# A change to a kernel

A Trainium2 kernel in raw Bass for eight cores. Each change is traced through the code before it is run; then its result is given, and at the end why.

## The inputs

From the reference program:

~~~python
kernel_name = 'mk_sandwich_d2_jaxref_r8_2bdd86'
~~~

The reference program's inputs, by name, type and shape, before any split over the cores:

~~~text
L0_attn_x: float32 [8, 512, 128]
L0_attn_Wq: float32 [128, 128]
L0_attn_gq: float32 [128]
L0_attn_bq: float32 [128]
L0_attn_Wk: float32 [128, 128]
L0_attn_gk: float32 [128]
L0_attn_bk: float32 [128]
L0_attn_Wv: float32 [128, 128]
L0_attn_gv: float32 [128]
L0_attn_bv: float32 [128]
L0_attn_Wp: float32 [128, 128]
L0_attn_bp: float32 [128]
L0_ffn_gate_w: float32 [16, 128]
L0_ffn_w1: float32 [16, 64, 128]
L0_ffn_w2: float32 [16, 128, 64]
L0_ffn_sfc1: float32 [256, 128]
L0_ffn_sfc2: float32 [256, 128]
L0_ffn_sfc3: float32 [128, 256]
L1_attn_W_Q: float32 [128, 128]
L1_attn_W_K: float32 [128, 128]
L1_attn_W_V: float32 [128, 128]
L1_attn_W_K_prime: float32 [128, 128]
L1_attn_W_O: float32 [128, 128]
L1_attn_alpha: float32 []
L1_ffn_wqkv: float32 [2, 128, 1536]
L1_ffn_q_scale: float32 [2, 64]
L1_ffn_k_scale: float32 [2, 64]
L1_ffn_wo: float32 [2, 512, 128]
L1_ffn_ln_g: float32 [2, 128]
L1_ffn_ln_b: float32 [2, 128]
L1_ffn_w1: float32 [2, 128, 682]
L1_ffn_b1: float32 [2, 682]
L1_ffn_w2: float32 [2, 341, 128]
L1_ffn_b2: float32 [2, 128]
~~~

## The kernel

This version passes the check below. Parts that the changes do not touch are left out, as marked.

~~~python
from contextlib import ExitStack
import numpy as np
import concourse.bass as bass
from concourse import mybir
ALU = mybir.AluOpType
ACT = mybir.ActivationFunctionType
AX = mybir.AxisListType
F32 = mybir.dt.float32
F32R = mybir.dt.float32r
BF16 = mybir.dt.bfloat16
U32 = mybir.dt.uint32
P = 128
B, N, D = 8, 512, 128
T = N // P
TILES = B * T
REST = TILES - T
CHUNKS = 4
CHUNK = REST // CHUNKS
EPS = 1e-5
NEG = -1e30
EXPERTS, HID_E, SHARED = 16, 64, 256
UNITS = SHARED // P + EXPERTS * HID_E // P
HEADS, HD = 16, 8
G = HEADS // 4
LAYERS, LH, LD = 2, 8, 64
INNER = LH * LD
PAIRS = LH // 2
BACK = 64
HID_F = 341
FF = [(0, 128), (128, 128), (256, HID_F - 256)]
def build(nc, x, wl0, gb, bp, gate, ew_a, ew_u, ew_d, wl1, alpha, wqkv, qks, wo, lngb, fw1, fb1, fw2, fb2,
          c_mat, c_sel, c_band, c_small, c_rot, out):
    ctx = ExitStack()
    with ctx:
        def sb(name, shape, dt=F32):
            return ctx.enter_context(nc.sbuf_tensor(name, shape, dt))
        def signal(name):
            return ctx.enter_context(nc.semaphore(name))
        ps = ctx.enter_context(nc.psum_tensor("ps", [P, 8, 512], F32))
        arena = ctx.enter_context(nc.sbuf_tensor("arena", [P, 8192], F32))
        arena2 = ctx.enter_context(nc.sbuf_tensor("arena2", [P, TILES * (D + 1)], F32))
        def part(start, *dims, arena=arena):
            names = "abcdef"[:len(dims)]
            size = int(np.prod(dims))
            flat = arena[:, start:start + size]
            if len(dims) == 1:
                return flat
            return flat.rearrange(f"p ({' '.join(names)}) -> p {' '.join(names)}", **dict(zip(names, dims)))
# ... lines 49 to 74 left out
        small = sb("small", [P, 81])
        half_neg = small[:, 0:16]
        iota = small[:, 16:32]
        one_at_hd, zero = small[:, 48:80], small[:, 80:81]
# ... lines 79 to 93 left out
        sig = part(2048, 3, N, arena=arena2)
        x_in = sb("x_in", [P, T, D])
        xa = sb("xa", [P, T, D])
        xb = sb("xb", [P, T, D])
        xc = xa
        o_rows = sb("o_rows", [P, T, D])
        xn = sb("xn", [P, T, D])
        xT = sb("xT", [P, N])
        hT = sb("hT", [P, N])
        y = x_in
        ln_st = sb("ln_st", [P, T, 6])
        ln_mv = sb("ln_mv", [P, T, 2])
        ln_ve = sb("ln_ve", [P, T])
        ln_rs = sb("ln_rs", [P, T])
        ln_nm = sb("ln_nm", [P, T])
        logit = sb("logit", [P, T, EXPERTS])
        top_v = sb("top_v", [P, T, 8])
        top_i = sb("top_i", [P, T, 8], U32)
        top_if = sb("top_if", [P, T, 2])
        top_d = sb("top_d", [P, T])
        top_w = sb("top_w", [P, 2, T])
        disp = sb("disp", [P, 4, T, EXPERTS])
        disp_p = sb("disp_p", [P, T, 3 * EXPERTS], BF16)
        disp_T = sb("disp_T", [3 * EXPERTS, N], BF16)
        act_h = sb("act_h", [P, 2, N])
        hid = sb("hid", [P, 2, N])
        cov = hid[:, 1, 0:D + 1]
        vv, vvw = hid[:, 0, 0:D], hid[:, 0, D:2 * D]
        rnd = sb("rnd", [P, 2, N], F32R)
        kz = sb("kz", [P, 2, 2, 4, N], F32R)
        q_max = sb("q_max", [P, 2, N], F32R)
# ... lines 125 to 132 left out
        o_nrm = sb("o_nrm", [P, 2, T * 4, HD])
        att = o_rows
        sq = part(0, 2, INNER)
        ssq = sb("ssq", [P, 2, LH])
# ... lines 137 to 144 left out
        v_loc = part(5120, T, INNER)
        rows_of = (y, o_rows, y)
        scratch = sb("scratch", [P, 1])
        half_st = sb("half_st", [P, 2, 2, 6])
# ... lines 149 to 181 left out
        s_var = signal("s_var")
        s_rstd = signal("s_rstd")
        s_rows = signal("s_rows")
# ... lines 185 to 188 left out
        a_var = signal("a_var")
        a_rstd = signal("a_rstd")
        a_rows = signal("a_rows")
# ... lines 192 to 262 left out
        FIRST_LOADS = [(mats[:], c_mat), (w0[:], wl0)]
        LOADS = {
# ... lines 265 to 272 left out
        FIRST_LOADED = 16 * len(FIRST_LOADS)
        LOADED = {use: 16 * len(loads) for use, loads in LOADS.items()}
        block = ctx.enter_context(nc.Block())
        STEPS = 2 * G
        STEP = 8
        EXP_AFTER = STEP + 4
        EXPS = STEP * STEPS
        BODIES = EXPS + EXP_AFTER + 5
        PROJECT_IN = {}
        for g in range(1, G):
            PROJECT_IN |= {16 * g - 13: 3 * g, 16 * g - 6: 3 * g + 1, 16 * g + 1: 3 * g + 2}
        ALL_SIX = -(-2 * (EXPS - EXP_AFTER) // 3) * 3
        def exp_bank(m):
            return m % 3 if m < ALL_SIX else (m - ALL_SIX) % 6
        KINDS = (1, 0, 2)
        def proj_bank(i):
            return i if i < 3 else 7
        ALL_PAIRS = T * PAIRS
        LAG = 2
        PROJECT = -2 * PAIRS + 2 - LAG
        TURN = PROJECT + 5
        OUTPUT = PAIRS + LAG + 1
        HALF_START = (2 * PAIRS + LAG + 2, 4 * PAIRS + LAG + 2)
        HALF_FF = (HALF_START[0] + 2, HALF_START[1] + 2)
        LEAD, LATE = 1 - PROJECT, -3
        LAST = HALF_FF[1] + 6
        LAYER_SLOTS = 29
        FIRST_PROBS = {max(0, PAIRS * t + TURN + 1 - LAG): t for t in range(T)}
        H2 = N // 2
        sum_bank, up_bank = (0, 7), (1, 3)
        def timetable():
            return [(l, s - l * LAYER_SLOTS) for s in range(-LEAD, (LAYERS - 1) * LAYER_SLOTS + LAST)
                    for l in range(LAYERS) if -LEAD <= s - l * LAYER_SLOTS < LAST]
        HALF_DONE = (HALF_FF[0] + 3, HALF_FF[1] + 4)
        def half_norm_no(l, h):
            return 5 + 2 * l + (h if l + 1 < LAYERS else 2 * h)
        def tile_in(n, first):
            t, r = divmod(n - first, PAIRS)
            return t if r == 0 and 0 <= t < T else None
        def wo_bank(t):
            return 1 if t < 2 else 7
        def turn_no(l, what, h):
            if what:
                return 5 + 4 * l + (2 if l + 1 < LAYERS else 1) * h
            return 3 + h if l == 0 else 2 + 4 * l + 2 * h
        def tiles_before(k):
            return T * (k - 1) if k <= 2 else 2 * T + 2 * (k - 3)
        def chunk_no(l, h, c):
            return 6 * l + 3 * h + c
        @block.sync
        def _(sp):
            def place_shifts(s):
                g, a = divmod(s, 2)
                sp.wait_ge(s_mT, s + 1)
                sp.wait_ge(s_qexp[a], 16 * (g + 1))
                sp.dma_start(q_exp[24 + a:P:32, a, :].bitcast(F32), mxT[:, a, :].bitcast(F32)).then_inc(s_shift[a], 16)
            def fill_keys(s):
                g, a = divmod(s, 2)
                sp.wait_ge(s_part, 3 * g + 1 + 2 * a)
                if g >= 2:
                    sp.wait_ge(s_exp, 2 * STEP * (s - 3))
                for j in range(4):
                    r = slice(32 * j, 32 * j + 32)
                    sp.dma_start(kz[r, g % 2, a, j, :].bitcast(F32), kk[r, a, :].bitcast(F32)).then_inc(s_fill[a], 16)
            def copy_queries(s):
                g, a = divmod(s, 2)
                if g >= 1:
                    sp.wait_ge(s_exp, 2 * STEP * (s - 1))
                sp.dma_start(q_exp[:, a, :].bitcast(F32), q_max[:, g % 2, :].bitcast(F32)).then_inc(s_qexp[a], 16)
            def store_out():
                for h in range(2):
                    half = slice(2 * h, 2 * h + 2)
                    sp.wait_ge(s_final, h + 1)
                    sp.dma_start(out_rows[:, half, :], xc[:, half, :]).then_inc(s_out, 16)
            sp.dma_start(x_in[:, :, :], x[:, 0:T, :]).then_inc(p_own, 16)
            for c in range(CHUNKS):
                r = slice(c * CHUNK, (c + 1) * CHUNK)
                sp.dma_start(x_rest[:, r, :], x[:, T + c * CHUNK:T + (c + 1) * CHUNK, :]).then_inc(p_rest[c], 16)
            for use, loads in LOADS.items():
                for dst, src in loads:
                    sp.dma_start(dst, src).then_inc(s_w[use], 16)
            fill_keys(0)
            for g in range(G):
# ... lines 356 to 365 left out
        def _(pool):
            pool.memset(xn_all[:, :, D:D + 1], 1.0).then_inc(p_one, 1)
            pool.wait_ge(s_small, 16)
            pool.wait_ge(p_var, 1)
            pool.tensor_tensor(ln_rs[:, :], ln_ve[:, :], half_neg[:, 0:T], ALU.pow).then_inc(p_rstd, 1)
            for c in range(CHUNKS):
                r = slice(c * CHUNK, (c + 1) * CHUNK)
                pool.wait_ge(p_var, c + 2)
                pool.tensor_tensor(r_rs[:, r], r_ve[:, r], half_neg[:, 0:CHUNK], ALU.pow)
                pool.drain()
                pool.tensor_tensor(r_nm[:, r], r_mv[:, r, 0], r_rs[:, r], ALU.mult)
                pool.drain()
                pool.tensor_scalar(r_nm[:, r], r_nm[:, r], -1.0, None, ALU.mult).then_inc(p_rstd, 1)
            pool.wait_ge(n_var, 1)
            pool.tensor_tensor(bn[:, 1, :], bn[:, 0, :], half_neg[:, 0:3], ALU.pow).then_inc(n_rstd, 1)
            pool.wait_ge(s_w["moe"], LOADED["moe"])
            pool.wait_ge(s_w0, FIRST_LOADED)
            pool.tensor_copy(ident_bf[:, :], ident)
            pool.tensor_copy(sel[:, :, :], sel_f[:, :, :]).then_inc(c_moe, 1)
            for k in range(1, 3):
                pool.wait_ge(a_var, k)
                pool.tensor_tensor(ln_rs[:, :], ln_ve[:, :], half_neg[:, 0:T], ALU.pow).then_inc(a_rstd, 1)
            pool.wait_ge(s_w["staged"], LOADED["staged"])
            pool.wait_ge(s_disp, 1)
            pool.memset(kz[:, :, :, :, :].bitcast(F32), 0.0)
            pool.memset(l_p[:, :, :], 0.0)
            pool.memset(waug[:, :, :, :, :, :], 0.0)
            pool.drain()
            pool.memset(hT[64:P, 0:1], 0.0)
            pool.drain().then_inc(s_zero, 1)
            for i in range(3):
                for r in range(3):
                    pool.tensor_copy(waug[:, i, :, :, r, :],
                                     w1_in[:, i, :].rearrange("p (g j d) -> p g j d", g=G, d=HD))
            pool.tensor_scalar(alpha_sb[:, 1:2], alpha_sb[:, 0:1], -1.0, 1.0, ALU.mult, ALU.add)
            pool.drain().then_inc(c_heads, 1)
            def rstd(k, m=T):
                pool.wait_ge(s_var, k)
                pool.tensor_tensor(ln_rs[:, 0:m], ln_ve[:, 0:m], half_neg[:, 0:m], ALU.pow).then_inc(s_rstd, 1)
            pool.tensor_tensor(v_aug[:, :, :, :].rearrange("p t h c -> p (t h) c"),
                               one_at_hd.unsqueeze(1).to_broadcast([P, T * HEADS, 32]),
                               zero.unsqueeze(2).to_broadcast([P, T * HEADS, 32]), ALU.add).then_inc(s_vone, 1)
            zero_b = zero.to_broadcast([P, LH // 2 * N])
            pool.tensor_tensor(q_bd[:, LH // 2:LH, :].rearrange("p h n -> p (h n)"), zero_b, zero_b, ALU.add)
            rstd(1)
            rstd(2)
            pool.tensor_copy(band[:, :, :], band_f[:, :, :])
            H = LD // 2
            for l in range(LAYERS):
                for i in range(2):
                    sc = qks_sb[:, l, i, :].unsqueeze(1).to_broadcast([P, T, LD])
                    pool.tensor_tensor(rot[:, l, 2 * i, :, :], rot_in[:, 2 * i, :, :], sc, ALU.mult)
                    for a in range(2):
                        pool.tensor_tensor(rot[:, l, 2 * i + 1, :, a * H:(a + 1) * H],
                                           rot_in[:, 2 * i + 1, :, a * H:(a + 1) * H],
                                           qks_sb[:, l, i, (1 - a) * H:(2 - a) * H].unsqueeze(1)
                                           .to_broadcast([P, T, H]), ALU.mult)
            pool.drain().then_inc(c_local, 1)
            pool.wait_ge(s_pv, 4 * STEPS)
            pool.tensor_tensor(q_bd[:, 0:LH // 2, :].rearrange("p h n -> p (h n)"), zero_b, zero_b, ALU.add)\
                .then_inc(s_qzero, 1)
            rstd(3)
            rstd(4)
            def inverse_norms(l, t, c):
                pool.wait_ge(l_ss, l * T + t + 1)
                pool.tensor_tensor(rn[:, t, c, :], ssq[:, c, :], half_neg[:, 0:LH], ALU.pow)\
                    .then_inc((l_rnq, l_rnk)[c], 1)
            def q_rows(l, t):
                i = l * T + t + 1
                pool.wait_ge(l_qprod, i)
                if i >= 2:
                    pool.wait_ge(l_qps, i - 1)
                pool.tensor_tensor(qk_rows[:, 0, :], rq[:, 0, :], rq[:, 1, :], ALU.add).then_inc(l_qrow, 1)
            def norm_probs(l, n):
                t, a = divmod(n, PAIRS)
                lo = P if t == 0 else BACK
                r = slice(2 * a, 2 * a + 2)
                pool.wait_ge(l_r, l * ALL_PAIRS + n + 1)
                pool.tensor_tensor(l_p[:, r, lo:2 * P], l_p[:, r, lo:2 * P],
                                   l_rec[:, r].unsqueeze(2).to_broadcast([P, 2, 2 * P - lo]), ALU.mult)\
                    .then_inc(l_pn, 1)
            for l, n in timetable():
# ... lines 448 to 458 left out
                if n in HALF_START:
                    rstd(half_norm_no(l, HALF_START.index(n)), 2)
                if l == LAYERS - 1 and n in HALF_DONE:
                    rstd(half_norm_no(l, HALF_DONE.index(n)) + 1, 2)
        @block.scalar
        def _(act):
            act.dma_start(small[:], c_small).then_inc(s_small, 16)
            for dst, src in FIRST_LOADS:
                act.dma_start(dst, src).then_inc(s_w0, 16)
            act.wait_ge(s_small, 16)
            act.activation(scratch[:, :], zero, ACT.Sigmoid)
# ... lines 470 to 486 left out
            act.copy(vvw[:, :], ps[:, 4, P:2 * P]).then_inc(s_vvw, 1)
            def columns(k, dst):
                act.wait_ge(s_turned, k)
                act.copy(dst, ps[:, 0, :]).then_inc(s_cols, 1)
            act.wait_ge(a_turned, 2)
            act.copy(xT[:, :], ps[:, 0, :]).then_inc(a_cols, 1)
# ... lines 493 to 504 left out
            def rounded(i):
                act.wait_ge(s_proj, i + 1)
                if i >= 2:
                    act.wait_ge(s_part, i - 1)
                act.activation(rnd[:, i % 2, :], ps[:, proj_bank(i), :], ACT.Identity,
                               bias=(0.0, k_one, kp_one)[KINDS[i % 3]]).then_inc(s_rnd, 1)
            def shifts(s):
                act.wait_ge(s_mps, s + 1)
                if s >= 2:
                    act.wait_ge(s_shift[s % 2], 16 * (s // 2))
                act.copy(mxT[:, s % 2, :], ps[0:4, 7, :]).then_inc(s_mT, 1)
            def exps(e):
                w, jp = divmod(e, 2)
                if jp == 0 and w >= 2:
                    act.wait_ge(s_pv, w - 1)
                for i in range(2):
                    m = 2 * e + i
                    act.wait_ge(s_sps, m + 1)
                    act.activation(prob[:, w % 2, 2 * jp + i, :], ps[:, exp_bank(m), :], ACT.Exp,
                                   scale=HD ** -0.5).then_inc(s_exp, 1)
# ... lines 525 to 548 left out
            def columns_late(l, h):
                act.wait_ge(s_turned, turn_no(l, 0, h))
                act.copy(hT[0:64, H2 * h:H2 * h + H2], ps[0:64, sum_bank[h], H2:N])
                w = H2 - h
                act.copy(hT[64:P, H2 * h + 1:H2 * h + 1 + w], ps[64:P, sum_bank[h], H2:H2 + w])\
                    .then_inc(s_cols, 1)
            def normed_columns(l, h):
                act.wait_ge(s_turned, turn_no(l, 1, h))
                act.activation(xT[:, H2 * h:H2 * h + H2], ps[:, sum_bank[h], 0:H2], ACT.Identity,
                               bias=lngb_sb[:, l, 1:2], scale=lngb_sb[:, l, 0:1]).then_inc(s_cols, 1)
            def gelu(l, h, c):
                i, m = chunk_no(l, h, c), FF[c][1]
                act.wait_ge(f_up, i + 1)
                if i >= 2:
                    act.wait_ge(f_hid, i - 1)
                act.activation(act_h[0:m, i % 2, 0:H2], ps[0:m, up_bank[h] + c % 2, 0:H2], ACT.Gelu,
                               bias=fb1_sb[0:m, l, 1, c:c + 1]).then_inc(f_act, 1)
            def squares(l, t):
                i = l * T + t + 1
                if i >= 2:
                    act.wait_ge(l_ss, i - 1)
                for j, c in enumerate((1, 0)):
                    act.wait_ge(l_qkv, 3 * (i - 1) + j + 1)
                    act.activation(sq[:, c, :], ps[:, c, :], ACT.Square).then_inc(l_sq, 1)
            def values(l, t):
                i = l * T + t + 1
                act.wait_ge(l_qkv, 3 * i)
                act.copy(v_loc[:, t, :], ps[:, 2, :]).then_inc(l_v, 1)
            def turned_k(l, t):
                act.wait_ge(l_kps, l * T + t + 1)
                act.copy(kT[:, :, t * P:(t + 1) * P], ps[:, 5, :].rearrange("p (a n) -> p a n", a=PAIRS))\
                    .then_inc(l_kT, 1)
            def turned_q(l, t):
                act.wait_ge(l_qps, l * T + t + 1)
                for e in range(2):
                    r = slice(64 * e, 64 * e + 64)
                    last = act.copy(q_bd[r, e:LH:2, t * P:(t + 1) * P],
                                    ps[r, 6, :].rearrange("p (a n) -> p a n", a=PAIRS))
                last.then_inc(l_qT, 1)
            def turned_probs(l, n):
                k = l * ALL_PAIRS + n + 1
                act.wait_ge(l_pps, k)
                if n >= 2:
                    act.wait_ge(l_pv, k - 2)
                act.copy(l_pT[:, n % 2, :, :, :].rearrange("p e k n -> p (e k n)"), ps[:, 5 + n % 2, :])\
                    .then_inc(l_pT_in, 1)
            def exps(l, n):
                t, a = divmod(n, PAIRS)
                k = l * ALL_PAIRS + n + 1
                lo = P if t == 0 else BACK
                act.wait_ge(l_max, k)
                if t >= 1:
# ... lines 601 to 607 left out
            def heads_out(l, t):
                act.wait_ge(l_pv, l * ALL_PAIRS + PAIRS * (t + 1))
                act.copy(l_oT[:, :, :].rearrange("p a n -> p (a n)"), ps[:, 7, :]).then_inc(l_o, 1)
# ... lines 611 to 644 left out
                if n == HALF_FF[1] + 3 and l + 1 < LAYERS:
                    act.activation(scratch[:, :], zero, ACT.Exp)
        @block.vector
        def _(dve):
            H = LD // 2
            def moments(src, var):
                for t in range(T):
                    dve.bn_stats(ln_st[:, t, :], src[:, t, :])
                dve.drain()
                for t in range(T):
                    dve.bn_aggr(ln_mv[:, t, :], ln_st[:, t, :])
                dve.drain()
                dve.tensor_scalar(ln_ve[:, :], ln_mv[:, :, 1], EPS, None, ALU.add).then_inc(var, 1)
            def normed(src, dst, rows=None):
                for t in range(T):
                    tile = dve.tensor_scalar(dst[:, t, :], src[:, t, :], ln_mv[:, t, 0:1], ln_rs[:, t:t + 1],
                                             ALU.subtract, ALU.mult)
                    if rows:
                        tile.then_inc(rows, 1)
                dve.drain()
            def residual(src, x_old, shifted, x_new, var):
                for t in range(T):
                    dve.scalar_tensor_tensor(shifted[:, t, :], src[:, t, :], ln_rs[:, t:t + 1], x_old[:, t, :],
                                             ALU.mult, ALU.add)
                dve.tensor_tensor(ln_nm[:, :], ln_mv[:, :, 0], ln_rs[:, :], ALU.mult)
                dve.drain()
                moments(shifted, var)
                for t in range(T):
                    dve.tensor_scalar(x_new[:, t, :], shifted[:, t, :], ln_nm[:, t:t + 1], None, ALU.subtract)
            dve.wait_ge(p_own, 16)
            moments(x_in, p_var)
            def rest_stats(c):
                r = slice(c * CHUNK, (c + 1) * CHUNK)
                dve.wait_ge(p_rest[c], 16)
                for t in range(c * CHUNK, (c + 1) * CHUNK):
                    dve.bn_stats(r_st[:, t, :], x_rest[:, t, :])
                dve.drain()
                for t in range(c * CHUNK, (c + 1) * CHUNK):
                    dve.bn_aggr(r_mv[:, t, :], r_st[:, t, :])
                dve.drain()
                dve.tensor_scalar(r_ve[:, r], r_mv[:, r, 1], EPS, None, ALU.add).then_inc(p_var, 1)
            dve.wait_ge(p_rstd, 1)
            for t in range(T):
                dve.tensor_scalar(xn_all[:, t, 0:D], x_in[:, t, :], ln_mv[:, t, 0:1], ln_rs[:, t:t + 1],
                                  ALU.subtract, ALU.mult).then_inc(p_rows, 1)
            for c in range(CHUNKS):
                rest_stats(c)
            dve.wait_ge(p_rstd, CHUNKS + 1)
            for t in range((CHUNKS - 1) * CHUNK, REST):
                dve.tensor_scalar(xn_all[:, T + t, 0:D], x_rest[:, t, :], r_rs[:, t:t + 1], r_nm[:, t:t + 1],
                                  ALU.mult, ALU.add).then_inc(p_last, 1)
            dve.wait_ge(s_w["norm"], LOADED["norm"])
            dve.tensor_scalar(bn[:, 4, :], gb_sb[:, 1:6:2], 4.0, -4.0, ALU.mult, ALU.add)
            dve.wait_ge(p_wcov, 1)
            dve.tensor_tensor(wcov[:, :, :], ps[:, 5, 0:3 * D].rearrange("p (i d) -> p i d", i=3), w0[:, 0:3, :],
                              ALU.mult).then_inc(p_prod, 1)
            dve.tensor_copy(h_mean[:, :], ps[:, 6, 0:3])
            dve.drain()
            dve.tensor_tensor(h_sq[:, :], h_mean[:, :], h_mean[:, :], ALU.mult)
            dve.drain()
            dve.wait_ge(p_diag, 1)
            dve.tensor_tensor(bn[:, 0, :], ps[:, 7, 0:3], h_sq[:, :], ALU.subtract)
            dve.drain()
            dve.tensor_scalar(bn[:, 0, :], bn[:, 0, :], 0.0, EPS, ALU.max, ALU.add).then_inc(n_var, 1)
            dve.wait_ge(n_rstd, 1)
            dve.scalar_tensor_tensor(bn[:, 2, :], bn[:, 1, :], 4.0, gb_sb[:, 0:6:2], ALU.mult, ALU.mult)
            dve.drain()
            dve.tensor_tensor(bn[:, 0, :], bn[:, 2, :], h_mean[:, :], ALU.mult)
            dve.drain()
            dve.tensor_tensor(bn[:, 3, :], bn[:, 4, :], bn[:, 0, :], ALU.subtract).then_inc(n_aff, 1)
            dve.wait_ge(s_vvps, 1)
            dve.tensor_tensor(vv[:, :], ps[:, 4, 0:P], blocks, ALU.mult).then_inc(s_vv, 1)
            dve.wait_ge(s_sig, 3)
            dve.tensor_tensor(sig[:, 0, :], sig[:, 0, :], sig[:, 1, :], ALU.mult).then_inc(s_qk, 1)
            dve.wait_ge(s_oput, 1)
            dve.tensor_tensor(xb[:, :, :], ps[:, 3, :].rearrange("p (t d) -> p t d", t=T),
                              bp_sb[:, :].unsqueeze(1).to_broadcast([P, T, D]), ALU.add)
            dve.drain()
            moments(xb, a_var)
            dve.wait_ge(a_rstd, 1)
            residual(xb, x_in, xb, xa, a_var)
            dve.wait_ge(a_rstd, 2)
            normed(xb, xn, a_rows)
            def rows_ready(tiles):
                dve.drain().then_inc(s_rows, tiles)
            def residual_norm(k, src, x_old, x_new, dst):
                moments(src, s_var)
                dve.wait_ge(s_rstd, k)
                residual(src, x_old, o_rows, x_new, s_var)
                dve.wait_ge(s_rstd, k + 1)
                normed(o_rows, dst, s_rows)
            dve.wait_ge(s_logit, 1)
            dve.tensor_copy(logit[:, :, :], ps[:, 6, 0:T * EXPERTS].rearrange("p (t e) -> p t e", t=T))
            dve.drain()
            for t in range(T):
                dve.max(top_v[:, t, :], logit[:, t, :])
            dve.drain()
            dve.tensor_tensor(top_d[:, :], top_v[:, :, 1], top_v[:, :, 0], ALU.subtract).then_inc(s_top, 1)
            for t in range(T):
                dve.max_index(top_i[:, t, :], top_v[:, t, :], logit[:, t, :])
            dve.drain()
            dve.tensor_copy(top_if[:, :, :], top_i[:, :, 0:2])
            dve.drain()
            iota_b = iota.unsqueeze(1).to_broadcast([P, T, EXPERTS])
            for i in range(2):
                dve.tensor_tensor(disp[:, i, :, :], iota_b,
# ... lines 751 to 753 left out
            for i in range(2):
                dve.tensor_tensor(disp[:, 2 + i, :, :], disp[:, i, :, :],
                                  top_w[:, i, :].unsqueeze(2).to_broadcast([P, T, EXPERTS]), ALU.mult)
            dve.drain()
            dve.tensor_tensor(disp[:, 0, :, :], disp[:, 2, :, :], disp[:, 3, :, :], ALU.add)
            dve.drain()
            E = EXPERTS
            dve.tensor_copy(disp_p[:, :, 0:E], disp[:, 0, :, :])
            dve.drain()
            dve.tensor_tensor(disp[:, 1, :, :], disp[:, 0, :, :], disp_p[:, :, 0:E], ALU.subtract)
            dve.drain()
            dve.tensor_copy(disp_p[:, :, E:2 * E], disp[:, 1, :, :])
            dve.drain()
            dve.tensor_tensor(disp_p[:, :, 2 * E:3 * E], disp[:, 1, :, :], disp_p[:, :, E:2 * E], ALU.subtract)\
                .then_inc(s_disp, 1)
            for n in range(UNITS):
                dve.wait_ge(s_silu, n + 1)
                if n >= 2:
                    dve.wait_ge(s_down, n - 1)
                dve.tensor_tensor(hid[:, n % 2, :], ps[:, 3 + n % 2, :], act_h[:, n % 2, :], ALU.mult)\
                    .then_inc(s_hid, 1)
            dve.wait_ge(s_down, UNITS)
            residual_norm(1, ps[:, 7, :].rearrange("p (t d) -> p t d", t=T), xa, xb, xn)
            def parts(i):
                g, kind = i // 3, KINDS[i % 3]
                dve.wait_ge(s_rnd, i + 1)
                if kind == 0 and g >= 2:
                    for a in range(2):
                        dve.wait_ge(s_qexp[a], 16 * (g - 1))
                if kind and g >= 1:
                    dve.wait_ge(s_fill[kind - 1], 64 * g)
                dst = q_max[:, g % 2, :] if kind == 0 else kk[:, kind - 1, :]
                dve.scalar_tensor_tensor(dst, rnd[:, i % 2, :], (q_low, k_low, kp_low)[kind],
                                         ps[:, proj_bank(i), :], ALU.mult, ALU.add).then_inc(s_part, 1)
            def maxima(n):
                s, qt, j = n // 16, n // 4 % 4, n % 4
                if s >= 2 and n % 16 == 0:
                    dve.wait_ge(s_mps, s - 1)
                dve.wait_ge(s_aps, n + 1)
                dve.tensor_reduce(mx[:, s % 2, qt, j:j + 1], ps[:, 3 + n % 3, :], AX.X, ALU.max,
                                  negate=True).then_inc(s_amax, 1)
            def output(s):
                g, a = divmod(s, 2)
                dve.wait_ge(s_ops, s + 1)
                o = ps[:, 7, :].rearrange("p (u c) -> p u c", c=32)
                dve.reciprocal(rec[:, :], o[:, :, HD])
                dve.drain()
                dve.scalar_tensor_tensor(o_nrm[:, a, :, :], o[:, :, 0:HD], alpha_sb[:, a:a + 1],
                                         rec[:, :].unsqueeze(2).to_broadcast([P, T * 4, HD]), ALU.mult, ALU.mult)\
                    .then_inc(s_onrm, 1)
                dve.drain()
                if a == 1:
                    first, second = (o_nrm[:, i, :, :].rearrange("p (t j) d -> p t (j d)", t=T) for i in range(2))
                    dve.tensor_tensor(att[:, :, 32 * g:32 * g + 32], first, second, ALU.add)
            dve.wait_ge(c_heads, 1)
            for i in range(3):
                parts(i)
            for k in range(BODIES):
                s, r = k // STEP - 1, k % STEP
                if k < EXPS:
                    maxima(2 * k)
                    maxima(2 * k + 1)
                if k - 1 in PROJECT_IN:
                    parts(PROJECT_IN[k - 1])
                if r == 7 and s >= 1:
                    output(s - 1)
            rows_ready(T)
            dve.wait_ge(s_lout, 1)
            residual_norm(3, ps[:, 1, :].rearrange("p (t d) -> p t d", t=T), xb, xc, y)
            def half_moments(l, h):
                dve.wait_ge(l_shps, 2 * l + h + 1)
                for i in range(2):
                    dve.bn_stats(half_st[:, i, 0, :], rows_of[l][:, 2 * h + i, 0:64])
                    dve.bn_stats(half_st[:, i, 1, :], ps[:, up_bank[h], 64 * i:64 * i + 64])
                dve.drain()
                for i in range(2):
                    dve.bn_aggr(ln_mv[:, i, :], half_st[:, i, :, :].rearrange("p a s -> p (a s)"))
                dve.drain()
                dve.tensor_scalar(ln_ve[:, 0:2], ln_mv[:, 0:2, 1], EPS, None, ALU.add).then_inc(s_var, 1)
            def half_normed(l, h):
                dve.wait_ge(s_rstd, half_norm_no(l, h))
                for i in range(2):
                    for dst, src in ((xn[:, 2 * h + i, 0:64], rows_of[l][:, 2 * h + i, 0:64]),
                                     (xn[:, 2 * h + i, 64:P], ps[:, up_bank[h], 64 * i:64 * i + 64])):
                        last = dve.tensor_scalar(dst, src, ln_mv[:, i, 0:1], ln_rs[:, i:i + 1],
                                                 ALU.subtract, ALU.mult)
                    last.then_inc(s_rows, 1)
                dve.drain()
            def hidden(l, h, c):
                i, m = chunk_no(l, h, c), FF[c][1]
                dve.wait_ge(f_act, i + 1)
                if i >= 2:
                    dve.wait_ge(f_down, i - 1)
                dve.scalar_tensor_tensor(hid[0:m, i % 2, 0:H2], ps[0:m, up_bank[h] + c % 2, H2:N],
                                         fb1_sb[0:m, l, 0, c:c + 1], act_h[0:m, i % 2, 0:H2],
                                         ALU.add, ALU.mult).then_inc(f_hid, 1)
            def ff_rows(l, h):
                src, dst = (v[:, 2 * h:2 * h + 2, :] for v in (rows_of[l], rows_of[l + 1]))
                dve.tensor_tensor(dst, src, fb2_sb[:, l, :].unsqueeze(1).to_broadcast([P, 2, D]), ALU.add)
                dve.drain()
                dve.wait_ge(f_down, chunk_no(l, h, 2) + 1)
                dve.tensor_tensor(dst, dst, ps[:, sum_bank[h], 0:H2].rearrange("p (t d) -> p t d", t=2), ALU.add)
                if l + 1 < LAYERS:
                    rows_ready(2)
                else:
                    dve.drain()
            def sums(l, t):
                i = l * T + t + 1
                dve.wait_ge(l_sq, 2 * i)
                if i >= 2:
                    dve.wait_ge(l_rnq, i - 1)
                dve.tensor_reduce(ssq[:, :, :], sq[:, :, :].rearrange("p i (h d) -> p i h d", d=LD), AX.X, ALU.add)
                dve.drain()
                dve.tensor_scalar(ssq[:, :, :], ssq[:, :, :], 1e-24, None, ALU.max).then_inc(l_ss, 1)
            def rotated(l, t, c):
                i = l * T + t + 1
                dve.wait_ge(l_sq, 2 * i - c)
                if i >= 2:
                    dve.wait_ge((l_qrow, l_krow)[c], i - 1)
                pa, pb = (rq[:, i, :].rearrange("p (h d) -> p h d", d=LD) for i in range(2)) if c == 0 else (ra, rb)
                src = ps[:, c, :].rearrange("p (h d) -> p h d", d=LD)
                cos = rot[:, l, 2 * c, t, :].unsqueeze(1).to_broadcast([P, LH, LD])
                dve.tensor_tensor(pa, src, cos, ALU.mult)
                for a in range(2):
                    sin = rot[:, l, 2 * c + 1, t, a * H:(a + 1) * H].unsqueeze(1).to_broadcast([P, LH, H])
                    last = dve.tensor_tensor(pb[:, :, a * H:(a + 1) * H], src[:, :, (1 - a) * H:(2 - a) * H], sin,
                                             ALU.mult)
                if c == 0:
                    last.then_inc(l_qprod, 1)
                else:
                    dve.drain()
                    dve.tensor_tensor(ra[:, :, :], ra[:, :, :], rb[:, :, :], ALU.add).then_inc(l_kread, 1)
            def scaled_k(l, t):
                i = l * T + t + 1
                dve.wait_ge(l_rnk, i)
                if i >= 2:
                    dve.wait_ge(l_kps, i - 1)
                dve.tensor_tensor(qk_rows[:, 1, :].rearrange("p (h d) -> p h d", d=LD), ra[:, :, :],
                                  rn[:, t, 1, :].unsqueeze(2).to_broadcast([P, LH, LD]), ALU.mult)\
                    .then_inc(l_krow, 1)
            def local_max(l, n):
                t, a = divmod(n, PAIRS)
                r = slice(2 * a, 2 * a + 2)
                if a == 0:
                    dve.wait_ge(l_rnq, l * T + t + 1)
                    dve.tensor_scalar(l_sc[:, t % 2, :], rn[:, t, 0, :], 8.0, None, ALU.mult)
                dve.wait_ge(l_s, l * ALL_PAIRS + n + 1)
                s2 = ps[:, 3 + a % 2, 0:2 * (BACK + P)].rearrange("p (e c) -> p e c", e=2)
                dve.tensor_reduce(l_mx[:, r], s2[:, :, BACK if t == 0 else 0:], AX.X, ALU.max, negate=True)
                dve.drain()
                dve.tensor_tensor(l_nb[:, r], l_mx[:, r], l_sc[:, t % 2, r], ALU.mult).then_inc(l_max, 1)
            def reciprocals(l, n):
                r = slice(2 * (n % PAIRS), 2 * (n % PAIRS) + 2)
                dve.wait_ge(l_exp, l * ALL_PAIRS + n + 1)
                dve.reciprocal(l_rec[:, r], l_sum[:, r]).then_inc(l_r, 1)
            def last_moments(h):
                for i in range(2):
                    dve.bn_stats(ln_st[:, i, :], y[:, 2 * h + i, :])
                dve.drain()
                for i in range(2):
                    dve.bn_aggr(ln_mv[:, i, :], ln_st[:, i, :])
                dve.drain()
                dve.tensor_scalar(ln_ve[:, 0:2], ln_mv[:, 0:2, 1], EPS, None, ALU.add).then_inc(s_var, 1)
            def last_added(h):
                half = slice(2 * h, 2 * h + 2)
                dve.wait_ge(s_rstd, half_norm_no(LAYERS - 1, h) + 1)
                for i in range(2):
                    dve.tensor_scalar(xn[:, 2 * h + i, :], y[:, 2 * h + i, :], ln_mv[:, i, 0:1],
                                      ln_rs[:, i:i + 1], ALU.subtract, ALU.mult)
                dve.drain()
                dve.tensor_tensor(xc[:, half, :], xc[:, half, :], xn[:, half, :], ALU.add).then_inc(s_final, 1)
            def output_added(l, t):
                dve.wait_ge(l_wo, l * T + t + 1)
                dve.tensor_tensor(rows_of[l][:, t, :], rows_of[l][:, t, :], ps[:, wo_bank(t), 0:D], ALU.add)\
                    .then_inc(l_res, 1)
# ... lines 929 to 969 left out
        def _(pe):
            def turn(src, dst, rows=None, count=0):
                for t in range(T):
                    if rows:
                        pe.wait_ge(rows, count + (t + 1))
                    last = pe.transpose(dst[:, t * P:(t + 1) * P], src[:, t, :], ident)
                return last
            pe.wait_ge(s_w0, FIRST_LOADED)
            pe.wait_ge(p_one, 1)
            def gram(i):
                last = pe.matmul(ps[:, 4, 0:D + 1], xn_all[:, i, 0:D], xn_all[:, i, :],
                                 start=(i == 0), stop=(i == TILES - 1))
                return last
# ... lines 983 to 1019 left out
            last.then_inc(s_oput, 1)
            def turn_rows(k, src):
                turn(src, ps[:, 0, :], s_rows, tiles_before(k)).then_inc(s_turned, 1)
            turn(xn, ps[:, 0, :], a_rows).then_inc(a_turned, 1)
            pe.wait_ge(a_cols, 2)
            pe.wait_ge(s_w["moe"], LOADED["moe"])
# ... lines 1026 to 1030 left out
            def down(n):
                pe.wait_ge(s_hid, n + 1)
                for t in range(T):
                    last = pe.matmul(ps[:, 7, t * P:(t + 1) * P], hid[:, n % 2, t * P:(t + 1) * P], wd_sb[:, n, :],
                                     start=(n == 0 and t == 0), stop=(n == UNITS - 1), skip_group_check=True)
                last.then_inc(s_down, 1)
# ... lines 1037 to 1060 left out
            def project_heads(i):
                g, kind = i // 3, KINDS[i % 3]
                pe.matmul(ps[:, proj_bank(i), :], waug[:, kind, g, :, :, :].rearrange("p j r d -> p (j r d)"),
                          xT[:, :], start=True, stop=True).then_inc(s_proj, 1)
            def scores_for_maxima(n):
                s, qt, j = n // 16, n // 4 % 4, n % 4
                g, a = divmod(s, 2)
                if n % 16 == 0:
                    pe.wait_ge(s_part, 3 * g + 2)
                    pe.wait_ge(s_fill[a], 64 * (g + 1))
                if n >= 3:
                    pe.wait_ge(s_amax, n - 2)
                pe.matmul(ps[:, 3 + n % 3, :], q_max[:, g % 2, qt * P:(qt + 1) * P], kz[:, g % 2, a, j, :],
                          start=True, stop=True).then_inc(s_aps, 1)
            def turn_maxima(s):
                pe.wait_ge(s_amax, 16 * (s + 1))
                for qt in range(T):
                    last = pe.transpose(ps[0:4, 7, qt * P:(qt + 1) * P], mx[:, s % 2, qt, :], ident)
                last.then_inc(s_mps, 1)
            def scores_for_exps(m):
                w, j = divmod(m, 4)
                s, kt = divmod(w, 4)
                g, a = divmod(s, 2)
                if m % 16 == 0:
                    pe.wait_ge(s_shift[a], 16 * (g + 1))
                if 3 <= m < ALL_SIX + 3:
                    pe.wait_ge(s_exp, m - 2)
                elif m >= ALL_SIX + 6:
                    pe.wait_ge(s_exp, m - 5)
                pe.matmul(ps[:, exp_bank(m), :], kz[:, g % 2, a, j, kt * P:(kt + 1) * P], q_exp[:, a, :],
                          start=True, stop=True).then_inc(s_sps, 1)
            def weigh(w):
                s, kt = divmod(w, 4)
                pe.wait_ge(s_exp, 4 * w + 4)
                if kt == 0 and s >= 1:
                    pe.wait_ge(s_oT, s)
                for j in range(4):
                    last = pe.matmul(ps[32 * j:32 * j + 32, 6, :], v_aug[:, kt, 4 * (s // 2) + j, :],
                                     prob[:, w % 2, j, :], start=(kt == 0), stop=(kt == T - 1))
                last.then_inc(s_pv, 1)
            def turn_output(s):
                pe.wait_ge(s_oT, s + 1)
                for t in range(T):
                    last = pe.transpose(ps[:, 7, t * P:(t + 1) * P], oT[:, t * P:(t + 1) * P], ident)
                last.then_inc(s_ops, 1)
# ... lines 1106 to 1139 left out
            def turn_half(l, what, h):
                k = turn_no(l, what, h)
                src = (rows_of[l], xn)[what]
                for i in range(2):
                    pe.wait_ge(s_rows, tiles_before(k) + i + 1)
                    o = H2 * (1 - what) + P * i
                    last = pe.transpose(ps[:, sum_bank[h], o:o + P], src[:, 2 * h + i, :], ident)
                last.then_inc(s_turned, 1)
            def project(l, t, c):
                i = l * T + t + 1
                if i >= 2:
                    pe.wait_ge((l_qprod, l_kread, l_v)[c], i - 1)
                pe.matmul(ps[:, c, :], hT[:, t * P:(t + 1) * P], wqkv_sb[:, l, c, :],
                          start=True, stop=True).then_inc(l_qkv, 1)
            def turn_q_or_k(l, t, c):
                i = l * T + t + 1
                rows, turned = ((l_qrow, l_qps), (l_krow, l_kps))[c]
                pe.wait_ge(rows, i)
                before = PAIRS * t + TURN + 1 - LAG
                if c == 0 and before >= 1:
                    pe.wait_ge(l_pT_in, l * ALL_PAIRS + before)
                for a in range(PAIRS):
                    last = pe.transpose(ps[:, 6 - c, a * P:(a + 1) * P], qk_rows[:, c, a * P:(a + 1) * P], ident)
                last.then_inc(turned, 1)
# ... lines 1164 to 1195 left out
            def local_weigh(l, n):
                t, a = divmod(n, PAIRS)
                pe.wait_ge(l_pT_in, l * ALL_PAIRS + n + 1)
                if a == 0 and t >= 1:
                    pe.wait_ge(l_o if wo_bank(t - 1) != 7 else l_res, l * T + t)
                for e in range(2):
                    h = 2 * a + e
# ... lines 1203 to 1208 left out
            def output_rows(l, t):
                pe.wait_ge(l_o, l * T + t + 1)
                if t == 0:
                    pe.wait_ge(l_kread, l * T + T)
                elif wo_bank(t) == wo_bank(t - 1):
                    pe.wait_ge(l_res, l * T + t)
                for a in range(PAIRS):
                    last = pe.matmul(ps[:, wo_bank(t), 0:D], l_oT[:, a, :], wo_sb[:, l, a, :],
                                     start=(a == 0), stop=(a == PAIRS - 1))
                last.then_inc(l_wo, 1)
            def shift_upper(l, h):
                pe.wait_ge(l_res, l * T + 2 * h + 2)
                up, v = up_bank[h], rows_of[l]
                pe.matmul(ps[:, up, 0:P].rearrange("p (t d) -> p t d", t=2), shift, v[:, 2 * h:2 * h + 2, 64:P],
                          start=True, stop=False)
                if h == 0:
                    last = pe.matmul(ps[:, up, 64:P], carry, v[:, 0, 64:P], start=False, stop=True)
                else:
                    last = pe.matmul(ps[:, up, 0:P].rearrange("p (t d) -> p t d", t=2), carry, v[:, 1:3, 64:P],
                                     start=False, stop=True)
                last.then_inc(l_shps, 1)
            def ff_up(l, h, c):
                o, m = FF[c]
                if c == 0:
                    pe.wait_ge(s_cols, turn_no(l, 1, h))
                if c >= 2:
                    pe.wait_ge(f_hid, chunk_no(l, h, c) - 1)
                for a in range(2):
                    w = (1 - a) * HID_F + o
                    last = pe.matmul(ps[0:m, up_bank[h] + c % 2, H2 * a:H2 * a + H2], fw1_sb[:, l, w:w + m],
                                     xT[:, H2 * h:H2 * h + H2], start=True, stop=True)
                last.then_inc(f_up, 1)
            def ff_down(l, h, c):
                i, m = chunk_no(l, h, c), FF[c][1]
                pe.wait_ge(f_hid, i + 1)
                for t in range(2):
                    last = pe.matmul(ps[:, sum_bank[h], t * P:(t + 1) * P], hid[0:m, i % 2, t * P:(t + 1) * P],
                                     fw2_sb[0:m, l, c, :], start=(c == 0 and t == 0), stop=(c == 2),
                                     skip_group_check=True)
                last.then_inc(f_down, 1)
# ... lines 1249 to 1331 left out
def kernel(**inputs):
# ... lines 1333 to 1336 left out
    def cat(parts, axis=1):
        return np.concatenate(parts, axis=axis)
    def rows(v, shape):
        return np.broadcast_to(v, shape)
    fb1 = np.zeros((LAYERS, 2, 3 * P), np.float32)
# ... lines 1342 to 1373 left out
    args = [nc.dram_tensor(k, a.shape, mybir.dt.from_np(a.dtype), kind="ExternalInput").ap()
            for k, a in cores[0].items()]
    args.append(nc.dram_tensor("out", (N, D), F32, kind="ExternalOutput").ap())
# ... lines 1377 to 1380 left out
~~~

## The check

Each version is built for the chip and then run in the instruction-level simulator with its race detector on. The run must end, and the outputs must be finite and agree with the reference within bounds. A version can fail by a data race, a semaphore race, a deadlock, NaN or inf, wrong values, a read of memory that it has not written, or a refusal by the build. The simulator fills memory that was never written with NaN and refuses most reads of bytes that still belong to an earlier tile.

## Change 1, to the kernel above

~~~diff
--- before.py
+++ after.py
@@ -106,6 +106,10 @@
         ln_ve = sb("ln_ve", [P, T])
         ln_rs = sb("ln_rs", [P, T])
         ln_nm = sb("ln_nm", [P, T])
+        ln_rs2 = sb("ln_rs2", [P, T])
+        x_mu = sb("x_mu", [P, T])
+        x_vk = sb("x_vk", [P, T])
+        ln_cov = sb("ln_cov", [P, T])
         logit = sb("logit", [P, T, EXPERTS])
         top_v = sb("top_v", [P, T, 8])
         top_i = sb("top_i", [P, T, 8], U32)
@@ -384,7 +388,7 @@
             pool.tensor_copy(sel[:, :, :], sel_f[:, :, :]).then_inc(c_moe, 1)
             for k in range(1, 3):
                 pool.wait_ge(a_var, k)
-                pool.tensor_tensor(ln_rs[:, :], ln_ve[:, :], half_neg[:, 0:T], ALU.pow).then_inc(a_rstd, 1)
+                pool.tensor_tensor((ln_rs, ln_rs2)[k - 1][:, :], ln_ve[:, :], half_neg[:, 0:T], ALU.pow).then_inc(a_rstd, 1)
             pool.wait_ge(s_w["staged"], LOADED["staged"])
             pool.wait_ge(s_disp, 1)
             pool.memset(kz[:, :, :, :, :].bitcast(F32), 0.0)
@@ -400,8 +404,9 @@
             pool.tensor_scalar(alpha_sb[:, 1:2], alpha_sb[:, 0:1], -1.0, 1.0, ALU.mult, ALU.add)
             pool.drain().then_inc(c_heads, 1)
             def rstd(k, m=T):
+                dst = ln_rs2 if k in (2, 4) else ln_rs
                 pool.wait_ge(s_var, k)
-                pool.tensor_tensor(ln_rs[:, 0:m], ln_ve[:, 0:m], half_neg[:, 0:m], ALU.pow).then_inc(s_rstd, 1)
+                pool.tensor_tensor(dst[:, 0:m], ln_ve[:, 0:m], half_neg[:, 0:m], ALU.pow).then_inc(s_rstd, 1)
             pool.tensor_tensor(v_aug[:, :, :, :].rearrange("p t h c -> p (t h) c"),
                                one_at_hd.unsqueeze(1).to_broadcast([P, T * HEADS, 32]),
                                zero.unsqueeze(2).to_broadcast([P, T * HEADS, 32]), ALU.add).then_inc(s_vone, 1)
@@ -657,22 +662,43 @@
                 dve.tensor_scalar(ln_ve[:, :], ln_mv[:, :, 1], EPS, None, ALU.add).then_inc(var, 1)
             def normed(src, dst, rows=None):
                 for t in range(T):
-                    tile = dve.tensor_scalar(dst[:, t, :], src[:, t, :], ln_mv[:, t, 0:1], ln_rs[:, t:t + 1],
+                    tile = dve.tensor_scalar(dst[:, t, :], src[:, t, :], ln_mv[:, t, 0:1], ln_rs2[:, t:t + 1],
                                              ALU.subtract, ALU.mult)
                     if rows:
                         tile.then_inc(rows, 1)
                 dve.drain()
-            def residual(src, x_old, shifted, x_new, var):
+            def residual_norm(k, src, x_old, shifted, x_new, dst, var, rstd, rows):
+                moments(src, var)
+                for t in range(T):
+                    dve.scalar_tensor_tensor(shifted[:, t, :], src[:, t, :], ln_mv[:, t, 0:1], x_old[:, t, :],
+                                             ALU.subtract, ALU.mult, accum_out=ln_cov[:, t:t + 1])
+                dve.drain()
+                dve.tensor_scalar(ln_cov[:, :], ln_cov[:, :], 2.0 / D, None, ALU.mult)
+                dve.drain()
+                dve.wait_ge(rstd, k)
+                dve.scalar_tensor_tensor(ln_ve[:, :], ln_rs[:, :], -EPS, ln_cov[:, :], ALU.mult, ALU.add)
+                dve.drain()
+                dve.tensor_tensor(ln_ve[:, :], ln_ve[:, :], ln_rs[:, :], ALU.mult)
+                dve.drain()
+                dve.tensor_tensor(ln_ve[:, :], ln_ve[:, :], x_vk[:, :], ALU.add).then_inc(var, 1)
                 for t in range(T):
                     dve.scalar_tensor_tensor(shifted[:, t, :], src[:, t, :], ln_rs[:, t:t + 1], x_old[:, t, :],
                                              ALU.mult, ALU.add)
                 dve.tensor_tensor(ln_nm[:, :], ln_mv[:, :, 0], ln_rs[:, :], ALU.mult)
                 dve.drain()
-                moments(shifted, var)
+                dve.tensor_tensor(ln_mv[:, :, 0], ln_nm[:, :], x_mu[:, :], ALU.add)
+                dve.drain()
+                dve.wait_ge(rstd, k + 1)
+                normed(shifted, dst, rows)
                 for t in range(T):
                     dve.tensor_scalar(x_new[:, t, :], shifted[:, t, :], ln_nm[:, t:t + 1], None, ALU.subtract)
+                dve.tensor_scalar(x_vk[:, :], ln_ve[:, :], 1.0, None, ALU.add)
+                dve.drain()
             dve.wait_ge(p_own, 16)
             moments(x_in, p_var)
+            dve.drain()
+            dve.tensor_scalar(x_vk[:, :], ln_ve[:, :], 1.0, None, ALU.add)
+            dve.tensor_copy(x_mu[:, :], ln_mv[:, :, 0])
             def rest_stats(c):
                 r = slice(c * CHUNK, (c + 1) * CHUNK)
                 dve.wait_ge(p_rest[c], 16)
@@ -720,19 +746,9 @@
             dve.tensor_tensor(xb[:, :, :], ps[:, 3, :].rearrange("p (t d) -> p t d", t=T),
                               bp_sb[:, :].unsqueeze(1).to_broadcast([P, T, D]), ALU.add)
             dve.drain()
-            moments(xb, a_var)
-            dve.wait_ge(a_rstd, 1)
-            residual(xb, x_in, xb, xa, a_var)
-            dve.wait_ge(a_rstd, 2)
-            normed(xb, xn, a_rows)
+            residual_norm(1, xb, x_in, o_rows, xa, xn, a_var, a_rstd, a_rows)
             def rows_ready(tiles):
                 dve.drain().then_inc(s_rows, tiles)
-            def residual_norm(k, src, x_old, x_new, dst):
-                moments(src, s_var)
-                dve.wait_ge(s_rstd, k)
-                residual(src, x_old, o_rows, x_new, s_var)
-                dve.wait_ge(s_rstd, k + 1)
-                normed(o_rows, dst, s_rows)
             dve.wait_ge(s_logit, 1)
             dve.tensor_copy(logit[:, :, :], ps[:, 6, 0:T * EXPERTS].rearrange("p (t e) -> p t e", t=T))
             dve.drain()
@@ -773,7 +789,7 @@
                 dve.tensor_tensor(hid[:, n % 2, :], ps[:, 3 + n % 2, :], act_h[:, n % 2, :], ALU.mult)\
                     .then_inc(s_hid, 1)
             dve.wait_ge(s_down, UNITS)
-            residual_norm(1, ps[:, 7, :].rearrange("p (t d) -> p t d", t=T), xa, xb, xn)
+            residual_norm(1, ps[:, 7, :].rearrange("p (t d) -> p t d", t=T), xa, o_rows, xb, xn, s_var, s_rstd, s_rows)
             def parts(i):
                 g, kind = i // 3, KINDS[i % 3]
                 dve.wait_ge(s_rnd, i + 1)
@@ -819,7 +835,7 @@
                     output(s - 1)
             rows_ready(T)
             dve.wait_ge(s_lout, 1)
-            residual_norm(3, ps[:, 1, :].rearrange("p (t d) -> p t d", t=T), xb, xc, y)
+            residual_norm(3, ps[:, 1, :].rearrange("p (t d) -> p t d", t=T), xb, o_rows, xc, y, s_var, s_rstd, s_rows)
             def half_moments(l, h):
                 dve.wait_ge(l_shps, 2 * l + h + 1)
                 for i in range(2):
~~~

### Trace

1. The hunks, in order.
 - Allocations: `ln_rs2`, `x_mu`, `x_vk`, `ln_cov`, each [P, 4] F32 (16 bytes a partition).
 - Pool, a-phase: the k=1 power goes to `ln_rs`, k=2 to `ln_rs2`.
 - Pool `rstd`: k in (2, 4) writes `ln_rs2`, any other k writes `ln_rs`.
 - DVE `normed`: scalar is now `ln_rs2`.
 - DVE `residual` and the old `residual_norm` become one function. The second `moments(shifted, var)` is replaced by a formula over `ln_cov`, `ln_rs`, `x_vk`, `x_mu`, and the `x_new` loop moves behind `normed`.
 - After `moments(x_in, p_var)`: `x_vk` and `x_mu` are seeded.
 - Three call sites: (xb, x_in, o_rows, xa, xn, a_*), (ps bank 7, xa, o_rows, xb, xn, s_*), (ps bank 1, xb, o_rows, xc, y, s_*).

2. Space: 64 bytes a partition of payload. The growth is small, and no sum can be formed from the printed lines.

3. Semaphore counts. In call 1, `moments` raises `a_var` to 1, Pool raises `a_rstd` to 1, DVE passes `wait_ge(rstd, k)`, and the last `ln_ve` add raises `a_var` to 2. Pool then raises `a_rstd` to 2 and DVE passes k+1 = 2. For s: call 2 gives `s_var` 1, 2 and call 3 gives 3, 4, matching `rstd(1)` to `rstd(4)`. Half norms begin at `half_norm_no(0, 0)` = 5, so their results go to `ln_rs`, which `half_normed` and `last_added` read. No cycle: each DVE wait follows the increment that Pool needs.

4. Row counts. `normed` still increments `rows` once a tile, four in each call. `turn(xn, ps[:, 0, :], a_rows)` waits for 1 to 4, and the s counts stay T per call as `tiles_before` expects.

5. Is the variance formula right? With rs the reciprocal root of var(src)+EPS, shifted = src·rs + x_old has variance var(src)·rs² + 2·rs·cov + var(x_old). Since var(src)·rs² = 1 − EPS·rs², variance + EPS is (var(x_old)+EPS+1) + rs·(2cov − EPS·rs). The code forms `ln_rs*-EPS + ln_cov`, multiplies by `ln_rs`, then adds `x_vk`. `ln_cov` is a sum of (src−mean)·x_old scaled by 2.0/D, which is 2cov because src is centred. `x_vk` is `ln_ve + 1.0`, with EPS already in `ln_ve`. The terms match.

6. Is `x_vk` right for calls 2 and 3? `x_new` = shifted − `ln_nm` has the variance of shifted, and `ln_ve` at the end of the call holds that variance plus EPS. `dve.tensor_scalar(x_vk[:, :], ln_ve[:, :], 1.0, ...)` renews it. x_old of call 2 is `xa`, the x_new of call 1; x_old of call 3 is `xb`, the x_new of call 2. The chain holds.

7. `x_mu` is never renewed; is it stale? `x_new` = (src − mean)·rs + x_old, and the first part has mean zero, so the row mean stays that of `x_in`. The mean of shifted is `ln_nm + x_mu`, which is what goes into `ln_mv[:, :, 0]` before `normed`. The constant is correct for all three calls.

8. First writes. `x_vk` and `x_mu` are written right after `moments(x_in, p_var)`, behind a drain that covers the final `ln_ve` write. Later `rest_stats` drains stand between them and call 1. `ln_rs2` is first written by Pool at `a_rstd` 2, and `normed` runs after that wait. `ln_cov` is written whole, four columns by `accum_out`, before its scaling.

9. DVE same-engine reads. The Trainium skill says that consecutive DVE ops do not make a read-after-write safe by themselves. The accumulating ops read `ln_mv`, drained inside `moments`. `ln_cov` is drained before the scaling and again after. Each of the three `ln_ve` steps has a drain before the next read. `ln_nm` and shifted are drained before the new `ln_mv` write, which is drained before `normed`. The final `x_vk` read of `ln_ve` sits several drains behind its write, and a closing drain follows.

10. Does the new `ln_ve` write overtake Pool? Pool's power k reads `ln_ve` and increments `rstd`; DVE writes `ln_ve` only after `wait_ge(rstd, k)`. The write at the next `moments` follows `wait_ge(rstd, k + 1)`. The `x_vk` update runs after that same wait and only reads.

11. Does Pool overwrite `ln_rs` under a reader? After call 1, DVE reads `ln_rs` last at the `ln_nm` multiply, which a drain covers. The next `ln_rs` writer waits for `s_var` 1, which comes later in DVE's order behind drains. `ln_rs2` is rewritten only at `s_var` 2 and 4, after `normed` and its drain. Using two buffers adds no unordered pair.

12. `o_rows` as shifted. In call 1 it replaces the in-place `xb`; nothing printed has written it yet, and its readers there are DVE's own. The first loop writes products into it, and the `ln_rs` loop overwrites them after drains. Before call 3, `att` (the same memory) is read by other engines. DVE waits for `s_lout` ahead of the call, as the old write into `o_rows` did. The products are written after that wait too, so the earlier write inside the call crosses no reader; the consumer lines are left out, but the governing wait is unmoved.

13. Late `x_new`: could some engine take `s_rows` as leave to read it? `xa` and `xb` as x_new are next read by DVE as x_old. `xc` is added to in `last_added` and stored only after `s_final`, long after the closing drain. In call 3, `normed` writes `y` = `x_in` before the `xc` loop; that loop reads `o_rows`, not `y`, so no operand is lost. `rows_of[1]` is `o_rows`, but DVE writes it only later.

14. Operands. The accumulating op takes src (`ps` bank 7 or 1, or `xb`), an SBUF [P,1] scalar and SBUF x_old: at most one PSUM tensor. All SBUF operands start at partition 0, so no quadrants differ. The Trainium skill describes the accumulator output as an accumulator read after the main op; it does not state this builder's reduce operator for `scalar_tensor_tensor`. The code relies on a sum. Bank 7 and bank 1 are read again, as src, after `wait_ge(rstd, k)`. The old `residual` read it at that same point, before the `s_rows` increments, so later users are held the same way.

15. Accuracy: the sum 1 + var + 2·rs·cov could cancel only when x_old nearly opposes the normalised src; in fp32 with 128 columns the loss is otherwise small.

16. Forecast: no race, count or algebra fault was found. The riskiest access is `accum_out=ln_cov[:, t:t + 1]`, closed by the `dve.drain()` before the 2.0/D scaling. The remaining doubt is the accumulator's reduce operator and unseen uses of the removed names. A pass is expected.

Verdict before the run: it passes the check (chance of passing: 85 in 100).

### Result

The version passed the check. It also gave the right result on a Trainium2 chip.

## Why change 1 passed

A near version failed with a data race:

~~~text
RaceCondition: Single-core race (core 0)
WRITE(ln_rs) without proper synchronization with prior op READ(ln_rs) which is DVE instruction #112, but this WRITE is only synchronized with DVE instructions through #111.
Prior Instruction I-1365 : DVE TensorScalarPtr out=[dt.float32@o_rows_set:[[512, 128], [1, 128]]] in=[dt.float32@xb_set:[[512, 128], [1, 128]], dt.float32@ln_rs_set:[[4, 128], [1, 1]], dt.float32@x_in_set:[[512, 128], [1, 128]]] op0=AluOpType.mult reverse0=False op1=AluOpType.add reverse1=False apply_transpose=False is_tensor_scalar_addr=False is_scalar_tensor_tensor=True is_tensor_tensor_scan=False negate_second_output=False 
[cut]
~~~

From that version to this one:

~~~diff
--- before.py
+++ after.py
@@ -107,4 +107,5 @@
         ln_rs = sb("ln_rs", [P, T])
         ln_nm = sb("ln_nm", [P, T])
+        ln_rs2 = sb("ln_rs2", [P, T])
         x_mu = sb("x_mu", [P, T])
         x_vk = sb("x_vk", [P, T])
@@ -388,5 +389,5 @@
             for k in range(1, 3):
                 pool.wait_ge(a_var, k)
-                pool.tensor_tensor(ln_rs[:, :], ln_ve[:, :], half_neg[:, 0:T], ALU.pow).then_inc(a_rstd, 1)
+                pool.tensor_tensor((ln_rs, ln_rs2)[k - 1][:, :], ln_ve[:, :], half_neg[:, 0:T], ALU.pow).then_inc(a_rstd, 1)
             pool.wait_ge(s_w["staged"], LOADED["staged"])
             pool.wait_ge(s_disp, 1)
@@ -404,6 +405,7 @@
             pool.drain().then_inc(c_heads, 1)
             def rstd(k, m=T):
+                dst = ln_rs2 if k in (2, 4) else ln_rs
                 pool.wait_ge(s_var, k)
-                pool.tensor_tensor(ln_rs[:, 0:m], ln_ve[:, 0:m], half_neg[:, 0:m], ALU.pow).then_inc(s_rstd, 1)
+                pool.tensor_tensor(dst[:, 0:m], ln_ve[:, 0:m], half_neg[:, 0:m], ALU.pow).then_inc(s_rstd, 1)
             pool.tensor_tensor(v_aug[:, :, :, :].rearrange("p t h c -> p (t h) c"),
                                one_at_hd.unsqueeze(1).to_broadcast([P, T * HEADS, 32]),
@@ -661,5 +663,5 @@
             def normed(src, dst, rows=None):
                 for t in range(T):
-                    tile = dve.tensor_scalar(dst[:, t, :], src[:, t, :], ln_mv[:, t, 0:1], ln_rs[:, t:t + 1],
+                    tile = dve.tensor_scalar(dst[:, t, :], src[:, t, :], ln_mv[:, t, 0:1], ln_rs2[:, t:t + 1],
                                              ALU.subtract, ALU.mult)
                     if rows:
~~~

The delicate place is the second power of each residual norm. The new code raises `var` with the three-step `ln_ve` formula, `.then_inc(var, 1)`, and only afterwards runs the `dve.scalar_tensor_tensor(... ln_rs[:, t:t + 1] ... ALU.mult, ALU.add)` loop and the `ln_nm` multiply, both of which read `ln_rs`. From that increment Pool is free to run its second power.

In the near version that power wrote `ln_rs`. The message names the pair's earlier half: a READ of `ln_rs` by DVE TensorScalarPtr with `op0=mult`, `op1=add`, output `o_rows_set`, inputs `xb_set`, `ln_rs_set`, `x_in_set`. That is the shifted loop of call 1. The message as printed does not name the instruction that writes. Counted over the printed DVE code without waits and drains, #111 is the `ln_ve` add that raises `a_var` to 2 and #112 is the first tile of that loop, so the write is Pool's second `a_var` power, which waits for that count.

Here `(ln_rs, ln_rs2)[k - 1]` and `dst = ln_rs2 if k in (2, 4) else ln_rs` send the second result elsewhere, and `normed` reads `ln_rs2` after `wait_ge(rstd, k + 1)`. The next `ln_rs` write waits for the first count of the next norm, behind drains. The kernel before the change needed no second buffer: its second `var` increment came from `moments(shifted, var)`, after the loop, the `ln_nm` multiply and a `dve.drain()`. The rule comes from the message and the code: a wait orders only what precedes its increment.

The trace in hindsight. Step 11 decides it, but thinly: it covers `ln_rs` across calls and says "Using two buffers adds no unordered pair", without stating that within a call the second power starts while DVE still reads `ln_rs`. Step 10 asks about Pool and `ln_ve`, not this pair. Counts recomputed: `a_var` 1, 2; `s_var` 1 to 4; half norms from 5, all right.

Step 12 holds as far as the printed lines show: the wait on `s_lout` does stand before call 3. Step 12 rested on left-out consumer lines and step 14 on a guess about the reduce operator; the run's correct values settle the latter as a sum.

To carry over. When a change raises a semaphore earlier than the last read of the buffer that the released engine will write, check that this engine now writes a different buffer, or that the reads still precede the increment.
